# A change to a kernel

A Trainium2 kernel in raw Bass. Each change is traced through the code before it is run; then its result is given, and at the end why.

## The inputs

From the reference program:

~~~python
kernel_name = 'mk_gps_d2_gnn_r8_571f91'
~~~

The reference program's inputs, by name, type and shape:

~~~text
x: float32 [6250, 256]
src: int32 [206250]
dst: int32 [206250]
L0_gnn_Wq: float32 [256, 256]
L0_gnn_bq: float32 [256]
L0_gnn_Wk: float32 [256, 256]
L0_gnn_bk: float32 [256]
L0_gnn_Wv: float32 [256, 256]
L0_gnn_bv: float32 [256]
L0_gnn_Wo: float32 [256, 256]
L0_gnn_bo: float32 [256]
L0_mix_W_qkv: float32 [256, 768]
L0_mix_b_qkv: float32 [768]
L0_mix_W_out: float32 [256, 256]
L0_mix_b_out: float32 [256]
L0_ffn_W1: float32 [256, 1024]
L0_ffn_b1: float32 [1024]
L0_ffn_Wg: float32 [1024, 8]
L0_ffn_bg: float32 [8]
L0_ffn_Wd: float32 [8, 1024, 256]
L0_ffn_bd: float32 [8, 256]
L1_gnn_W_left: float32 [512, 256]
L1_gnn_b_left: float32 [256]
L1_gnn_W_right: float32 [256, 256]
L1_mix_Wq: float32 [256, 256]
L1_mix_bq: float32 [256]
L1_mix_Wk: float32 [256, 256]
L1_mix_bk: float32 [256]
L1_mix_Wv: float32 [256, 256]
L1_mix_bv: float32 [256]
L1_mix_Wfc: float32 [256, 256]
L1_mix_bfc: float32 [256]
L1_ffn_W_gat: float32 [256, 16]
L1_ffn_att_src: float32 [4, 4]
L1_ffn_att_dst: float32 [4, 4]
L1_ffn_b_gat: float32 [16]
L1_ffn_ln_gamma: float32 [16]
L1_ffn_ln_beta: float32 [16]
L1_ffn_W1: float32 [4, 256, 512]
L1_ffn_b1: float32 [4, 512]
L1_ffn_W2: float32 [4, 512, 256]
L1_ffn_b2: float32 [4, 256]
L1_ffn_edge_index: int32 [2, 131072]
~~~

## The kernel

This version passes the check below. Parts that the changes do not touch are left out, as marked.

~~~python
from contextlib import ExitStack
import numpy as np
import concourse.bass as bass
from concourse import mybir
ALU = mybir.AluOpType
ACT = mybir.ActivationFunctionType
F32 = mybir.dt.float32
BF16 = mybir.dt.bfloat16
I32 = mybir.dt.int32
AX = mybir.AxisListType
P = 128
N = 6250
C = 256
NT = 50
# ... lines 15 to 25 left out
def after_dma(eng, sem, t, per=1):
    wait_reg(eng, sem, (t + 1 + PRIME) * (16 * per))
def loaded(eng, sem, t, s, per=1, slots=2):
    wait_reg(eng, sem, (t - s) * (16 * per // slots) + 16 * per)
class Chain:
    def __init__(self, eng, sem, per):
        self.eng, self.sem, self.per = eng, sem, per
# ... lines 33 to 66 left out
def semaphores(nc, c, before="", after=""):
    held = []
    def sem(name):
        held.append(nc.alloc_semaphore(before + name + after))
        return held[-1]
# ... lines 72 to 80 left out
def row_of(ap):
    return ap.rearrange("(a n) -> a n", a=1)
def prime(sp, sems, dma_sems=()):
# ... lines 84 to 93 left out
        sem = semaphores(nc, c)
# ... lines 95 to 141 left out
BLK = 13
LA = 1612
NBA = LA // BLK
HEADS = 8
DK = C // HEADS
NSUP = 806
STEP = 2 * P
NSTEP = 856
SC = 7
NSP = SC * P
CS = 8
CT = 2 * CS
NCH = NSTEP // CS
TW = 3 * P + 1
D33 = DK + 1
VW = HEADS * D33
KW = C + VW
class LaneLists:
# ... lines 160 to 164 left out
        sb = lambda name, shape, dt=F32: c.enter_context(nc.sbuf_tensor("l_" + name, shape, dt))
# ... lines 166 to 173 left out
        self.same_done, self.kept = sem("l_same_done"), sem("l_kept")
# ... lines 175 to 182 left out
    def keep(self, sp):
        sp.wait_ge(self.in_done, 64)
        sp.wait_ge(self.same_done, 1)
        sp.dma_start(self.k.SRCL, self.k.srci[:]).then_inc(self.kept, 16)
        sp.dma_start(self.k.SAMEL, self.k.same[:]).then_inc(self.kept, 16)
        sp.wait_ge(self.kept, 32)
# ... lines 189 to 191 left out
    def dve_start(self, dve):
        k, dstf = self.k, self.dstf
        link = self.link = Chain(dve, self.dve_done, None)
# ... lines 195 to 202 left out
        dve.tensor_tensor(k.same[:, 1:LA], dstf[:, 1:LA], dstf[:, 0:LA - 1], ALU.is_equal).then_inc(self.same_done, 1)
# ... lines 204 to 225 left out
def project_nodes(nc, k, w):
    W3 = 6 * C
    with ExitStack() as c:
        sb = lambda name, shape, dt=F32: c.enter_context(nc.sbuf_tensor(name, shape, dt))
        sem = semaphores(nc, c)
# ... lines 231 to 268 left out
        q2_done, acc_done = sem("q2_done"), sem("acc_done")
# ... lines 270 to 273 left out
        tiles = [var_ready, rstd_ready, xn_done, xT_ps, xT_sb, proj_done, evac_done, mean_done, sq_done,
# ... lines 275 to 301 left out
        def _(sp):
# ... lines 303 to 307 left out
            for tile, src, o, n in [(braw, w["L0_gnn_bq"], 0, C), (braw, w["L0_gnn_bk"], C, C), (braw, w["L0_gnn_bv"], 2 * C, C),
                                    (bcat, w["L0_mix_b_qkv"], 3 * C, 3 * C)]:
                sp.dma_start(tile[:, o:o + n], src.partition_broadcast(P)).then_inc(w_in, 16)
# ... lines 311 to 339 left out
        def _(dve):
# ... lines 341 to 388 left out
            dve.tensor_copy(bcat[:, 0:3 * C].rearrange("p (g h d) -> p g h d", g=3, h=HEADS), by_head(braw[:])).then_inc(w_turned, 1)
# ... lines 390 to 398 left out
            dve.tensor_scalar(cn[:], cr[:], 1e-12, float(np.sqrt(N)), ALU.max, ALU.mult).then_inc(fin, 1)
# ... lines 400 to 406 left out
        def _(act):
            step = Chain(act, act_step, 2)
            def head(t, s):
                after(act, xT_ps, t)
                after(act, proj_done, t - 1)
                act.activation(xT[:], psT[:], ACT.Copy).then_inc(xT_sb, 1)
# ... lines 413 to 426 left out
        def _(pe):
# ... lines 428 to 442 left out
            def tail(t, s, fill):
# ... lines 444 to 451 left out
                last.then_inc(acc_done, 1)
# ... lines 453 to 464 left out
def rank_nodes(nc, k, cnt, nt, length, start, pos_i, inc_i, tag):
    with ExitStack() as c:
        sb = lambda name, shape, dt=F32: c.enter_context(nc.sbuf_tensor(name + tag, shape, dt))
        sem = semaphores(nc, c, after=tag)
# ... lines 469 to 473 left out
        psA = c.enter_context(nc.psum_tensor("psA" + tag, [P, 512], F32))
        psB = c.enter_context(nc.psum_tensor("psB" + tag, [P, 512], F32))
        summed, step = sem("summed"), sem("rank_step")
# ... lines 477 to 505 left out
def at(eng, sem, c, per, i):
    v = c * per + i + 1
    if not isinstance(v, int) or v > 0:
        wait_reg(eng, sem, v)
def plan_steps(nc, k, w):
    with ExitStack() as c:
        sb = lambda name, shape, dt=F32: c.enter_context(nc.sbuf_tensor("p_" + name, shape, dt))
        sem = semaphores(nc, c, before="p_")
# ... lines 514 to 521 left out
        a_i, bsc_i = sb("a_i", [P, SC], I32), sb("bsc_i", [P, SC], I32)
        bsr, first = sb("bsr", [1, NSP]), sb("first", [1, NSP])
        ls, ld = sb("ls", [P, SC, STEP], I32), sb("ld", [P, SC, STEP], I32)
        lsf, ldf, rel = (sb(x, [P, SC, STEP]) for x in ("lsf", "ldf", "rel"))
# ... lines 526 to 528 left out
        flg = sb("flg", [P, SC, 2, 4])
        turned = sb("turned", [P, NSP, 2])
        turned_i = sb("turned_i", [P, NSP, 2], I32)
        psA = c.enter_context(nc.psum_tensor("p_psA", [P, 512], F32))
# ... lines 533 to 540 stand in the diff
        TT = 2 * NSP
        def on_steps(ap):
            return ap.rearrange("(c p) -> p c", p=P)
        def on_tiles(ap):
            return ap.rearrange("(c p g) -> p c g", p=P, g=2)
        @block.sync
        def _(sp):
# ... lines 548 to 550 left out
            sp.dma_start(row_of(k.SRCP[EA:NSUP * STEP]), pad[:, 0, :]).then_inc(copied, 16)
            sp.dma_start(row_of(k.DSTP[EA:NSUP * STEP]), pad[:, 1, :]).then_inc(copied, 16)
            sp.dma_start(row_of(k.DLAST[0:1]), none[:]).then_inc(ends_out, 16)
            sp.dma_start(row_of(k.DFIRST[TT:TT + 1]), none[:]).then_inc(ends_out, 16)
            sp.wait_ge(b_done, 2)
            sp.dma_start(on_steps(k.STEPB), bsc[:], allow_slow_non_contiguous=True).then_inc(steps_out, 16)
            sp.dma_start(on_steps(k.STEPI), bsc_i[:], allow_slow_non_contiguous=True).then_inc(steps_out, 16)
            sp.wait_ge(steps_out, 32)
            sp.dma_start(bsr[:], row_of(k.STEPB)).then_inc(steps_in, 16)
            sp.dma_start(k.step_i[:], row_of(k.STEPI)).then_inc(steps_in, 16)
            sp.wait_ge(ends_done, 2)
            sp.dma_start(on_tiles(k.DFIRST[0:TT]), df[:], allow_slow_non_contiguous=True).then_inc(ends_out, 16)
            sp.dma_start(on_tiles(k.DLAST[1:TT + 1]), dz[:], allow_slow_non_contiguous=True).then_inc(ends_out, 16)
# ... lines 564 to 571 stand in the diff
            sp.wait_ge(flags_done, 1)
            sp.dma_start(k.FLG.rearrange("(c p g) f -> p c (g f)", p=P, g=2), flg[:].rearrange("p c g f -> p c (g f)")).then_inc(kept, 16)
# ... lines 574 to 580 stand in the diff
            pool.memset(pad[:, 1, :], N).then_inc(padded, 1)
            pool.memset(none[:], -7.0).then_inc(padded, 1)
            pool.iota(sidx_i[:], [[P, SC]], 0, 1).then_inc(padded, 1)
            pool.memset(T3[:, :, 0:1], -BIG).then_inc(padded, 1)
# ... lines 585 to 587 left out
            for lst, tab in ((ld, k.DSTP), (ls, k.SRCP)):
                for j in range(SC):
                    pool.indirect_dma_start(lst[:, j, :], None, tab.rearrange("(a b) -> a b", b=STEP),
                                            bass.IndirectOffsetOnAxis(ap=a_i[:, j:j + 1], axis=0)).then_inc(gathered, 16)
        @block.tensor
        def _(pe):
            pe.matmul(psA[:, 0:NT], k.ones[:], k.cnt[:], start=True, stop=True).then_inc(summed, 1)
            for r in range(2):
                pe.wait_ge(lists_done, 1 + 2 * r)
                if r:
                    pe.wait_ge(turn_sb, 1)
                for i in range(2 * SC):
                    table = rel if r == 0 else lsf
# ... lines 601 to 603 left out
        def _(dve):
# ... lines 605 to 624 left out
            link(dve.tensor_tensor(cmp[:], sidx[:].unsqueeze(2).to_broadcast([P, SC, NT]),
                                   TI[:].unsqueeze(1).to_broadcast([P, SC, NT]), ALU.is_ge))
            link(dve.tensor_reduce(bs[:], cmp[:], AX.X, ALU.add))
            link(dve.tensor_tensor(cmp[:], cmp[:], dl[:].unsqueeze(1).to_broadcast([P, SC, NT]), ALU.mult))
            link(dve.tensor_reduce(xs[:], cmp[:], AX.X, ALU.add))
            link(dve.tensor_tensor(a[:], sidx[:], xs[:], ALU.subtract))
            dve.tensor_scalar(a_i[:], a[:], float(NSUP - 1), None, ALU.min).then_inc(a_done, 1)
            dve.tensor_scalar(bsc[:], bs[:], float(NT - 1), None, ALU.min).then_inc(b_done, 1)
            dve.wait_ge(b_done, 1)
# ... lines 634 to 641 stand in the diff
            dve.tensor_copy(df[:].rearrange("p c g -> p (c g)"), d[:, :, 0]).then_inc(ends_done, 1)
            dve.tensor_copy(dz[:].rearrange("p c g -> p (c g)"), d[:, :, P - 1]).then_inc(ends_done, 1)
            for j in range(SC):
                last = dve.tensor_scalar(rel[:, j, :], ldf[:, j, :], b128[:, j:j + 1], None, ALU.subtract)
            last.then_inc(lists_done, 1)
            dve.wait_ge(lists_done, 1)
# ... lines 648 to 651 left out
            dve.tensor_scalar(T3[:, :, P + 1:TW], T3[:, :, P + 1:TW], -BIG, None, ALU.mult).then_inc(lists_done, 1)
            dve.tensor_copy(lsf[:], ls[:]).then_inc(lists_done, 1)
# ... lines 654 to 664 left out
            dve.tensor_scalar(flg[:, :, :, 3], both[:], -1.0, None, ALU.add).then_inc(flags_done, 1)
# ... lines 666 to 674 left out
def window_masks(nc, k):
    with ExitStack() as c:
        sb = lambda name, shape, dt=F32: c.enter_context(nc.sbuf_tensor("wm_" + name, shape, dt))
        sem = semaphores(nc, c, before="wm_")
# ... lines 679 to 681 left out
        made, step = sem("made"), sem("step")
        block = c.enter_context(nc.Block())
        @block.gpsimd
        def _(pool):
            pool.iota(col_i[:], [[1, P]], 0, 0).then_inc(made, 1)
            pool.iota(part_i[:], [[1, 1]], 0, 1).then_inc(made, 1)
        @block.vector
        def _(dve):
            link = Chain(dve, step, None)
            link.start_once()
            dve.wait_ge(made, 2)
            link(dve.tensor_scalar(low_i[:], part_i[:], HEADS - 1, None, ALU.bitwise_and))
            link(dve.tensor_scalar(part_i[:], part_i[:], 3, None, ALU.logical_shift_right))
            link(dve.tensor_scalar(col_i[:], col_i[:], HEADS - 1, None, ALU.bitwise_and))
            link(dve.tensor_copy(low[:], low_i[:]))
            link(dve.tensor_copy(high[:], part_i[:]))
            link(dve.tensor_copy(colh[:], col_i[:]))
            link(dve.tensor_scalar(k.selh[:], k.iota[:, 0:HEADS], low[:, 0:1], None, ALU.is_equal))
            link(dve.tensor_scalar(k.maskj[:], k.iota[:, 0:CT], high[:, 0:1], None, ALU.is_equal))
            link(dve.tensor_scalar(k.selT[:], colh[0:HEADS, :], k.part[0:HEADS, 0:1], None, ALU.is_equal))
# ... lines 702 to 708 stand in the diff
        kv = sb("kv", [P, 2, CT, KW])
        oht = sb("oht", [P, 2, CT * P])
        oh = k.hold[:, 0:2 * CT * P].rearrange("p (s t n) -> p s t n", s=2, t=CT)
        t3 = k.hold[:, 2 * CT * P:2 * CT * P + 2 * TW].rearrange("p (s f) -> p s f", s=2)
# ... lines 713 to 719 stand in the diff
        R, E = (sb(n, [P, P]) for n in ("R", "E"))
        rhs1 = sb("rhs1", [P, 2, CT])
        xs, ys, rhs2 = sb("xs", [HEADS, CT + 1]), sb("ys", [HEADS, CT + 1]), sb("rhs2", [HEADS, 2, CT])
        junk, inr = sb("junk", [P, 2, CT]), sb("inr", [P, 2])
        fd, fx, gm, ohrow = sb("fd", [HEADS, 1]), sb("fx", [HEADS, 1]), sb("gm", [HEADS, HEADS]), sb("ohrow", [HEADS, P])
        psQ = c.enter_context(nc.psum_tensor("e_psQ", [P, 2, 4, C], F32))
        psA = c.enter_context(nc.psum_tensor("e_psA", [P, 2, 512], F32))
        psX = c.enter_context(nc.psum_tensor("e_psX", [P, 512], F32))
# ... lines 728 to 742 stand in the diff
        def chunks(eng, body):
            body(0, 0)
            body(1, 1)
            with eng.Fori(1, (NCH - 3) // 2) as j:
# ... lines 747 to 749 left out
                body(i, i % 2)
        def first_of(i):
            return isinstance(i, int) and i == 0
        def last_of(i):
# ... lines 754 to 763 stand in the diff
            def ahead(i, s):
                at(sp, q_ps, i - 2, 4, 3)
                sp.dma_start(oht[:, s, :], k.REL.rearrange("s e -> (s e)")[bass.ds(i * CT * P, CT * P)].partition_broadcast(P))\
# ... lines 767 to 781 stand in the diff
            def body(i, s):
                if inside(i + 2):
                    ahead(i + 2, s)
                if inside(i + 1):
                    behind(i + 1, 1 - s)
# ... lines 787 to 793 stand in the diff
                for g in range(4):
                    at(pool, agg_ps, i - 2, CS, 2 * g + 1)
                    for t in range(4 * g, 4 * g + 4):
                        pool.indirect_dma_start(kv[:, s, t, :], None, k.KV,
                                                bass.IndirectOffsetOnAxis(ap=idx[:, s, t:t + 1], axis=0)).then_inc(kv_in[s][g], 16)
# ... lines 799 to 833 stand in the diff
                                     acc[:, bass.ds(b[t // 2 % 4] + 1, 1), 0:C].rearrange("p a n -> p (a n)"), start=True, stop=True)
                last.then_inc(q_ps, 1)
            def turn_scores(i):
# ... lines 837 to 851 stand in the diff
                if g % 2 == 0:
                    b = windows(mybir.EngineType.PE, 2 * g, 4)
                expand(0, 0, g, b)
            turn_scores(0)
            b = windows(mybir.EngineType.PE, CS, 4)
            expand(1, 1, 0, b)
            expand(1, 1, 1, b)
            def body(i, s):
                more = inside(i + 1)
# ... lines 861 to 877 stand in the diff
                at(pe, pv_done, i - 1, 4, 3)
                pe.transpose(psP[:, 0:P], E[:], k.ident[:]).then_inc(p_ps, 1)
                if inside(i + 2):
                    b = windows(mybir.EngineType.PE, i * CS + 2 * CS, 4)
                    expand(i + 2, s, 0, b)
# ... lines 883 to 896 stand in the diff
            dve.memset(xs[:], -BIG).then_inc(set_done, 1)
            dve.memset(ys[:], -BIG).then_inc(set_done, 1)
            dve.wait_ge(set_done, 2)
            link = Chain(dve, x_step, LINKS)
            def score(i, s, g):
                tiles = slice(4 * g, 4 * g + 4)
                loaded(dve, kv_in[s][g], i, s, per=4)
                at(dve, q_ps, i, 4, g)
                dve.tensor_tensor(kv[:, s, tiles, 0:C], psQ[:, g % 2], kv[:, s, tiles, 0:C], ALU.mult).then_inc(mul_done, 1)
                at(dve, mul_done, i, 4, g)
                dve.tensor_reduce(S[:, tiles, :], kv[:, s, tiles, 0:C].rearrange("p t (h d) -> p t h d", h=HEADS), AX.X, ALU.add)\
                    .then_inc(s_done, 1)
            def scans(i, s):
# ... lines 910 to 913 left out
                dve.tensor_tensor(rhs1[:], k.maskj[:].unsqueeze(1).to_broadcast([P, 2, CT]),
                                  FL[:, P - 1:P + 1].unsqueeze(2).to_broadcast([P, 2, CT]), ALU.mult).then_inc(x1_done, 1)
            def carries(i, s):
# ... lines 917 to 921 left out
                dve.tensor_tensor(rhs2[:, 1, :], ys[:, 1:CT + 1], flg[:, s, 1:CT + 1, 0], ALU.add).then_inc(x2_done, 1)
# ... lines 923 to 939 left out
            def weigh(i, s, g):
                tiles = slice(4 * g, 4 * g + 4)
                v = kv[:, s, tiles, C:KW].rearrange("p t (h d) -> p t h d", h=HEADS)
                if g == 0:
                    at(dve, p_ps, i, 1, 0)
                p = psP[:, 4 * g * HEADS:(4 * g + 4) * HEADS].rearrange("p (t h) -> p t h", h=HEADS)\
                    .unsqueeze(3).to_broadcast([P, 4, HEADS, D33])
                dve.tensor_tensor(v, p, v, ALU.mult).then_inc(pv_done, 1)
            def correct(i, b):
                at(dve, fac_ps, i, 1, 0)
# ... lines 950 to 991 stand in the diff
                weigh(i, s, 0)
                correct(i, b)
# ... lines 994 to 1007 stand in the diff
    with ExitStack() as c:
        sb = lambda name, shape, dt=F32: c.enter_context(nc.sbuf_tensor(name + tag, shape, dt))
        sem = semaphores(nc, c, after=tag)
# ... lines 1011 to 1017 left out
        ends_in, step, exp_done, spread, turned, joined, stored, pool_set = (sem("j_" + n) for n in (
# ... lines 1019 to 1023 left out
        def _(sp):
            sp.dma_start(ends[:], table.rearrange("(p i) f -> p i f", i=length)[:, length - 1, :]).then_inc(ends_in, 16)
# ... lines 1026 to 1037 left out
        def _(dve):
            link = Chain(dve, step, None)
            link.start_once()
            dve.tensor_scalar(diag[:], k.ident[:], last_node, None, ALU.mult).then_inc(diag_done, 1)
# ... lines 1042 to 1046 left out
            for h in range(heads):
                if H:
                    m = D1 * H + h
                    dve.tensor_scalar(diag[:], k.ident[:], ends[:, m:m + 1], None, ALU.mult).then_inc(diag_done, 1)
# ... lines 1051 to 1055 left out
                    dve.wait_ge(exp_done, h + 1)
# ... lines 1057 to 1067 left out
        def _(act):
            if H:
                for h in range(H):
                    act.wait_ge(x_done, h + 1)
                    act.activation(X[:], X[:], ACT.Exp, scale=scale).then_inc(exp_done, 1)
        @block.tensor
        def _(pe):
            pe.wait_ge(diag_done, 1)
            pe.matmul(ps[:, 0:P], k.ones[:], diag[:], start=True, stop=True).then_inc(spread, 1)
            for h in range(heads):
                if H:
                    pe.wait_ge(diag_done, h + 2)
                    pe.matmul(ps[:, 0:P], k.ones[:], diag[:], start=True, stop=True).then_inc(spread, 1)
                pe.wait_ge(wm_done, h + 1)
                pe.transpose(psW[:, 0:P], X[:], k.ident[:]).then_inc(turned, 1)
# ... lines 1083 to 1088 left out
TG = EG // P
HG = 64
LG = EG // P + HG
HE = 4
SB = 8
class GatCount:
# ... lines 1095 to 1098 left out
        sb = lambda name, shape, dt=F32: c.enter_context(nc.sbuf_tensor("c_" + name, shape, dt))
# ... lines 1100 to 1127 left out
    def dve_start(self, dve):
        k, nat, nat_i, tmp_i = self.k, self.nat, self.nat_i, self.tmp_i
        link = self.link = Chain(dve, self.setup, None)
        link.start_once()
        dve.wait_ge(self.nat_in, 32)
        dve.tensor_scalar(nat[:, 0, :], nat_i[:, 0, :], float(N - 1), None, ALU.min).then_inc(self.nat_done, 1)
# ... lines 1134 to 1153 left out
def attention_output(nc, k, w):
    with ExitStack() as c:
        sb = lambda name, shape, dt=F32: c.enter_context(nc.sbuf_tensor("b_" + name, shape, dt))
        sem = semaphores(nc, c, before="b_")
        wo, wout = sb("wo", [P, KC, C]), sb("wout", [P, KC, C])
        bias, bias2 = sb("bias", [P, C]), sb("bias2", [P, C])
# ... lines 1160 to 1169 left out
        step, z_done, att_done, ps_T, sb_T, ps_O, xb_done, out_done = (sem(n) for n in (
            "step", "z_done", "att_done", "ps_T", "sb_T", "ps_O", "xb_done", "out_done"))
        count = GatCount(nc, k, w, c, sem)
# ... lines 1173 to 1175 left out
        def _(sp):
# ... lines 1177 to 1180 left out
            sp.dma_start(bias[:], w["L0_mix_b_out"].partition_broadcast(P)).then_inc(w_in, 16)
            sp.dma_start(bias2[:], w["L0_gnn_bo"].partition_broadcast(P)).then_inc(w_in, 16)
# ... lines 1183 to 1194 left out
        def _(dve):
            link = Chain(dve, step, None)
            link.start_once()
            def attend(t, s):
# ... lines 1199 to 1201 left out
                dve.tensor_tensor(att[:, s, :].rearrange("p (d h) -> p h d", h=HEADS), v, r, ALU.mult).then_inc(att_done, 1)
            def finish(t, s, first=False):
# ... lines 1204 to 1207 left out
                dve.tensor_tensor(xo[:, s, :], xt[:, s, :], bias[:], ALU.add).then_inc(xb_done, 1)
# ... lines 1209 to 1233 left out
        def _(act):
            def body(t, s):
                after(act, ps_T, t)
                after(act, ps_O, t - 2)
                act.activation(aT[:, s], psT[:, 0:6], ACT.Copy).then_inc(sb_T, 1)
# ... lines 1239 to 1267 left out
        sb = lambda name, shape, dt=F32: c.enter_context(nc.sbuf_tensor("o_" + name, shape, dt))
# ... lines 1269 to 1271 left out
        self.oht = sb("oht", [P, 2, SB, P])
# ... lines 1273 to 1316 left out
        link = Chain(dve, self.setup, None)
# ... lines 1318 to 1411 left out
GT = 5
# ... lines 1413 to 1417 left out
def routed_ffn(nc, k, w, second, x_in_dram, x_out_dram):
    EX = 4 if second else 8
# ... lines 1420 to 1422 left out
    with ExitStack() as c:
        sb = lambda name, shape, dt=F32: c.enter_context(nc.sbuf_tensor(name + tag, shape, dt))
        sem = semaphores(nc, c, after=tag)
# ... lines 1426 to 1436 left out
        if not second:
            wg, bg = sb("wg", [P, MH, EX]), sb("bg", [P, EX])
            L, X8, oh, cand = (sb(n, [P, GT, EX]) for n in ("L", "X8", "oh", "cand"))
# ... lines 1440 to 1534 left out
        def _(dve):
# ... lines 1536 to 1580 left out
            def body(g, s, more):
# ... lines 1582 to 1586 left out
                for i in range(GT):
                    acc = xg[:, s, i, :]
# ... lines 1589 to 1616 left out
        def _(act):
            act.wait_ge(w_in, 16 * (16 if second else 20))
            def body(g, s, more):
# ... lines 1620 to 1625 left out
                for m in range(MH):
                    if sort and m in breaks:
                        sort.act_step(act, *slot(g, breaks.index(m)))
                    for h in range(2):
                        after_step(act, hp_done, g, HS, 2 * m + h)
                        act.activation(H[:, m, h * HALF:(h + 1) * HALF], psH[:, h, 0:HALF], ACT.Gelu,
                                       bias=b1[:, m:m + 1]).then_inc(h_done, 1)
# ... lines 1633 to 1694 left out
def normed_nodes(nc, k, w):
    CA = C + 1
    with ExitStack() as c:
        sb = lambda name, shape, dt=F32: c.enter_context(nc.sbuf_tensor("n_" + name, shape, dt))
        sem = semaphores(nc, c, before="n_")
# ... lines 1700 to 1706 left out
        set_done, var_ready, rstd_ready, xn_done, xm_done, acc_done, stored, ln_step, fin = (sem(n) for n in (
# ... lines 1708 to 1778 left out
def fold_second_layer(nc, k, w):
    CA = C + 1
    with ExitStack() as c:
        sb = lambda name, shape, dt=F32: c.enter_context(nc.sbuf_tensor("g_" + name, shape, dt))
        sem = semaphores(nc, c, before="g_")
# ... lines 1784 to 1799 left out
        w_in, iota_done, step, turned, turned_sb, mm, mm_sb = (sem(n) for n in (
# ... lines 1801 to 1893 left out
SLE = 4
def edge_sums(nc, k):
    with ExitStack() as c:
        sb = lambda name, shape, dt=F32: c.enter_context(nc.sbuf_tensor("s_" + name, shape, dt))
        sem = semaphores(nc, c, before="s_")
        idx = sb("idx", [P, SLE, BLK], I32)
# ... lines 1900 to 1902 left out
        idx_in = [sem(f"idx_in{s}") for s in range(SLE)]
        x_in = [sem(f"x_in{s}") for s in range(SLE)]
        stored = [sem(f"stored{s}") for s in range(SLE)]
        step, sums_done, set_done, carried = sem("step"), sem("sums_done"), sem("set_done"), sem("carried")
# ... lines 1907 to 1964 left out
def second_layer_nodes(nc, k, w):
    with ExitStack() as c:
        sb = lambda name, shape, dt=F32: c.enter_context(nc.sbuf_tensor("m_" + name, shape, dt))
        sem = semaphores(nc, c, before="m_")
        idx = sb("idx", [P, 2, 2], I32)
# ... lines 1970 to 1987 left out
        stored_x, stored_g, ln_step, step = sem("stored_x"), sem("stored_g"), sem("ln_step"), sem("step")
# ... lines 1989 to 2007 left out
        def _(pool):
            def gather(t, s):
                after(pool, idx_done, t)
                after(pool, hn_done, t - 2)
                for i, tab in enumerate((k.PS, k.INS)):
                    pool.indirect_dma_start(r[:, s, i, :], None, tab,
                                            bass.IndirectOffsetOnAxis(ap=idx[:, s, i:i + 1], axis=0)).then_inc(r_in[s], 16)
# ... lines 2015 to 2019 left out
        def _(dve):
# ... lines 2021 to 2026 left out
            def index(t, s):
# ... lines 2028 to 2030 left out
                dve.tensor_copy(idx[:, s, 1:2], k.inc_i[:, bass.ds(t, 1)]).then_inc(idx_done, 1)
            def body(t, s):
# ... lines 2033 to 2037 left out
                dve.tensor_scalar(hn[:], rsum[:], rc[:, bass.ds(t, 1)], None, ALU.mult).then_inc(hn_done, 1)
# ... lines 2039 to 2066 left out
        def _(act):
            def body(t, s):
                after(act, ps_T, t)
                after(act, ps_O, t - 1)
                act.activation(hT[:], psT[:], ACT.Copy).then_inc(sb_T, 1)
                after(act, ps_U, t)
                after(act, ps_G, t - 1)
                act.activation(yT[:], psU[:], ACT.Copy).then_inc(sb_U, 1)
# ... lines 2075 to 2103 left out
def gat_edges(nc, k):
    GB = 16
    R = 24
    with ExitStack() as c:
        sb = lambda name, shape, dt=F32: c.enter_context(nc.sbuf_tensor("t_" + name, shape, dt))
        sem = semaphores(nc, c, before="t_")
# ... lines 2110 to 2113 left out
        same, bias = sb("same", [P, LG]), sb("bias", [P, LG])
        gn = sb("gn", [P, NT, R])
        gr = sb("gr", [P, 2, GB, R])
        idx = sb("idx", [P, 2, GB], I32)
        first_f, first_i, g0 = sb("first_f", [P, 1]), sb("first_i", [P, 1], I32), sb("g0", [P, R])
        sd_in, gn_in, zeroed, zero_st, placed, z_in, first_done, g0_in, moved, idx_done, step, e_done, x_done, p_done, stored = (
            sem(n) for n in ("sd_in", "gn_in", "zeroed", "zero_st", "placed", "z_in", "first_done", "g0_in", "moved",
# ... lines 2121 to 2126 left out
        def _(sp):
# ... lines 2128 to 2130 left out
            sp.wait_ge(zeroed, 1)
# ... lines 2132 to 2139 left out
        def _(pool):
            pool.memset(z[:], 0.0).then_inc(zeroed, 1)
# ... lines 2142 to 2146 left out
            pool.wait_ge(first_done, 1)
            pool.indirect_dma_start(g0[:], None, k.G, bass.IndirectOffsetOnAxis(ap=first_i[:], axis=0)).then_inc(g0_in, 16)
            def gather(b, s):
                after(pool, idx_done, b)
                after(pool, moved, b - 2)
                for j in range(GB):
                    pool.indirect_dma_start(gr[:, s, j, :], None, k.G,
                                            bass.IndirectOffsetOnAxis(ap=idx[:, s, j:j + 1], axis=0)).then_inc(g_in[s], 16)
            ring(pool, gather, n=nb)
        @block.vector
        def _(dve):
# ... lines 2158 to 2167 left out
            dve.tensor_copy(first_i[:], first_f[:]).then_inc(first_done, 1)
            def index(b, s):
                dve.tensor_copy(idx[:, s, :], sd[:, bass.ds(b * GB, GB), 0]).then_inc(idx_done, 1)
            def move(b, s):
                loaded(dve, g_in[s], b, s, per=GB)
                dve.tensor_copy(g[:, bass.ds(b * GB, GB), :], gr[:, s]).then_inc(moved, 1)
# ... lines 2174 to 2215 left out
def gat_gates(nc, k, w):
    R = 24
    with ExitStack() as c:
        sb = lambda name, shape, dt=F32: c.enter_context(nc.sbuf_tensor("h_" + name, shape, dt))
        sem = semaphores(nc, c, before="h_")
# ... lines 2221 to 2231 left out
        v_in, r_in, step, d_done, d_exp, var_done, rstd_done, x_done, x_exp = (sem(n) for n in (
# ... lines 2233 to 2235 left out
        def _(sp):
            for i, n in enumerate(("L1_ffn_b_gat", "L1_ffn_ln_gamma", "L1_ffn_ln_beta")):
                sp.dma_start(vec[:, i, :], w[n].partition_broadcast(P)).then_inc(v_in, 16)
# ... lines 2239 to 2310 left out
def program(nc, w, out, scratch):
    k = Core()
    with ExitStack() as c:
        sb = lambda name, shape, dt=F32: c.enter_context(nc.sbuf_tensor(name, shape, dt))
        k.ident, k.ones = sb("ident", [P, P]), sb("ones", [P, P])
# ... lines 2316 to 2327 left out
        k.STEPB, k.STEPI, k.FIRST = scratch("STEPB", [NSP]), scratch("STEPI", [NSP], I32), scratch("FIRST", [NSP])
        k.DLAST, k.DFIRST = scratch("DLAST", [2 * NSP + 1]), scratch("DFIRST", [2 * NSP + 1])
        k.SRCL, k.SAMEL = scratch("SRCL", [P, LA], I32), scratch("SAMEL", [P, LA])
        k.first, k.last = sb("first", [P, 1]), sb("last", [P, 1])
# ... lines 2332 to 2343 left out
        k.SD, k.ZD = scratch("SD", [P * LG, 2], I32), scratch("ZD", [P * LG, HE])
        k.PG, k.ING = scratch("PG", [P * LG, 24]), scratch("ING", [P + 1, 24])
        constants(nc, k, w["x"])
        with ExitStack() as ca:
            lane = lambda name, dt: ca.enter_context(nc.sbuf_tensor(name, [P, LA], dt))
            k.srci, k.dsti, k.same = lane("srci", I32), lane("dsti", I32), lane("same", F32)
            project_nodes(nc, k, w)
            rank_nodes(nc, k, k.cnt[:], NT, LA, k.start[:], k.pos_i[:], k.inc_i[:], "_a")
        with ExitStack() as cg:
            k.hold = cg.enter_context(nc.sbuf_tensor("hold", [P, 5 * TG], F32))
# ... lines 2354 to 2362 stand in the diff
                    window_masks(nc, k)
                    edge_attention(nc, k, w)
                attention_output(nc, k, w)
            rank_nodes(nc, k, k.cnt2[:], HG, LG, k.start2[:], k.pos2_i[:], k.inc2_i[:], "_g")
            routed_ffn(nc, k, w, False, k.X1, k.X2)
        with ExitStack() as ca:
            lane = lambda name, dt: ca.enter_context(nc.sbuf_tensor(name, [P, LA], dt))
            k.srci, k.same = lane("srci2", I32), lane("same2", F32)
# ... lines 2371 to 2397 left out
~~~

## The check

Each version is built for the chip and then run in the instruction-level simulator with its race detector on. The run must end, and the outputs must be finite and agree with the reference within bounds. A version can fail by a data race, a semaphore race, a deadlock, NaN or inf, wrong values, a read of memory that it has not written, or a refusal by the build. The simulator fills memory that was never written with NaN and refuses most reads of bytes that still belong to an earlier tile.

## Change 1, to the kernel above

~~~diff
--- before.py
+++ after.py
@@ -533,8 +533,8 @@
         psS = c.enter_context(nc.psum_tensor("p_psS", [P, 4, 4, P], F32))
         padded, copied, summed, step, a_done, b_done = (sem(x) for x in (
             "padded", "copied", "summed", "step", "a_done", "b_done"))
-        gathered, steps_out, steps_in, first_done, lists_done, ends_done = (sem(x) for x in (
-            "gathered", "steps_out", "steps_in", "first_done", "lists_done", "ends_done"))
+        gathered, steps_out, steps_in, lists_done, ends_done = (sem(x) for x in (
+            "gathered", "steps_out", "steps_in", "lists_done", "ends_done"))
         ends_out, ends_in, flags_done, turn_ps, turn_sb, kept = (sem(x) for x in (
             "ends_out", "ends_in", "flags_done", "turn_ps", "turn_sb", "kept"))
         block = c.enter_context(nc.Block())
@@ -564,8 +564,6 @@
             sp.wait_ge(ends_out, 64)
             sp.dma_start(pl[:], on_tiles(k.DLAST[0:TT]), allow_slow_non_contiguous=True).then_inc(ends_in, 16)
             sp.dma_start(nf[:], on_tiles(k.DFIRST[1:TT + 1]), allow_slow_non_contiguous=True).then_inc(ends_in, 16)
-            sp.wait_ge(first_done, 2)
-            sp.dma_start(row_of(k.FIRST), first[:]).then_inc(kept, 16)
             sp.wait_ge(lists_done, 2)
             sp.dma_start(k.REL.rearrange("(c p) e -> p c e", p=P), rel[:]).then_inc(kept, 16)
             sp.dma_start(k.T3D.rearrange("(c p g) f -> p c (g f)", p=P, g=2), T3[:].rearrange("p (c g) f -> p c (g f)", g=2)).then_inc(kept, 16)
@@ -574,7 +572,7 @@
             sp.wait_ge(turn_sb, 2)
             sp.dma_start(k.SRCI, turned_i[:].rearrange("p s g -> p (s g)")).then_inc(kept, 16)
             sp.dma_start(k.RELT, turned[:].rearrange("p s g -> p (s g)")).then_inc(kept, 16)
-            sp.wait_ge(kept, 16 * 6)
+            sp.wait_ge(kept, 16 * 5)
         @block.gpsimd
         def _(pool):
             pool.memset(pad[:, 0, :], 0).then_inc(padded, 1)
@@ -634,8 +632,10 @@
             dve.tensor_copy(bsc_i[:], bsc[:]).then_inc(b_done, 1)
             link(dve.tensor_scalar(b128[:], bs[:], float(P), None, ALU.mult))
             dve.wait_ge(steps_in, 32)
-            dve.memset(first[:, 0:1], 0.0).then_inc(first_done, 1)
-            dve.tensor_tensor(first[:, 1:NSP], bsr[:, 1:NSP], bsr[:, 0:NSP - 1], ALU.is_equal).then_inc(first_done, 1)
+            dve.memset(first[:, 0:1], 0.0)
+            link(dve.tensor_tensor(first[:, 1:NSP], bsr[:, 1:NSP], bsr[:, 0:NSP - 1], ALU.is_equal))
+            link(dve.scalar_tensor_tensor(out=first[:], in0=bsr[:], scalar=float(-NT - 1), in1=first[:], op0=ALU.add, op1=ALU.mult))
+            link(dve.tensor_scalar(k.step_r[:], first[:], float(NT + 1), None, ALU.add))
             dve.wait_ge(gathered, 16 * 2 * SC)
             link(dve.tensor_copy(ldf[:], ld[:]))
             d = ldf[:].rearrange("p c (g e) -> p (c g) e", e=P)
@@ -702,7 +702,7 @@
             link(dve.tensor_scalar(k.negpart[:], k.part[:], -1.0, None, ALU.mult))
 def edge_attention(nc, k, w):
     scale = float(DK) ** -0.5
-    LINKS = 11
+    LINKS = 10
     with ExitStack() as c:
         sb = lambda name, shape, dt=F32: c.enter_context(nc.sbuf_tensor("e_" + name, shape, dt))
         sem = semaphores(nc, c, before="e_")
@@ -713,7 +713,6 @@
         flg = sb("flg", [HEADS, 2, CT + 1, 4])
         idx = sb("idx", [P, 2, CT], I32)
         relt = sb("relt", [P, 2, CT])
-        first = sb("first", [P, 2, CS])
         S = sb("S", [P, CT, HEADS])
         FL = sb("FL", [P, 2 * P])
         F, L = FL[:, 0:P], FL[:, P:2 * P]
@@ -728,15 +727,15 @@
         psP = c.enter_context(nc.psum_tensor("e_psP", [P, 512], F32))
         ST, M1, M2, FAC = psX[:, 0:P], psX[0:HEADS, P:P + 2 * CT], psX[:, 2 * P:2 * P + 2 * CT], psX[:, 3 * P:3 * P + HEADS]
         set_done, table_in, q_in, zeroed = sem("set_done"), sem("table_in"), sem("q_in"), sem("zeroed")
-        rel_in, t3_in, flg_in, idx_in, relt_in, first_in = ([sem(f"{n}_in{s}") for s in range(2)] for n in (
-            "rel", "t3", "flg", "idx", "relt", "first"))
+        rel_in, t3_in, flg_in, idx_in, relt_in = ([sem(f"{n}_in{s}") for s in range(2)] for n in (
+            "rel", "t3", "flg", "idx", "relt"))
         kv_in = [[sem(f"kv_in{s}_{g}") for g in range(4)] for s in range(2)]
         q_ps, st_ps, m1_ps, m2_ps, p_ps, fac_ps, agg_ps = (sem(n) for n in (
             "q_ps", "st_ps", "m1_ps", "m2_ps", "p_ps", "fac_ps", "agg_ps"))
         mul_done, s_done, x1_done, x2_done, x3_done, g_done, pv_done, acc_done = (sem(n) for n in (
             "mul_done", "s_done", "x1_done", "x2_done", "x3_done", "g_done", "pv_done", "acc_done"))
-        exp_done, oht_done, oh_done, oht_abs, oh_abs = (sem(n) for n in (
-            "exp_done", "oht_done", "oh_done", "oht_abs", "oh_abs"))
+        exp_done, oht_done, oh_done, oht_abs, oh_abs, fac_done = (sem(n) for n in (
+            "exp_done", "oht_done", "oh_done", "oht_abs", "oh_abs", "fac_done"))
         x_step = sem("x_step")
         block = c.enter_context(nc.Block())
         acc = k.QA
@@ -754,10 +753,10 @@
             return isinstance(i, int) and i == NCH - 1
         def inside(i):
             return not isinstance(i, int) or i < NCH
-        def windows(engine, first, n):
+        def windows(engine, first, n, table=k.step_i):
             return nc.values_load_multi_w_load_instructions(
-                k.step_i[0:1, bass.ds(first, n)], engines=[engine], min_val=0, max_val=NT - 1,
-                skip_runtime_bounds_check_because="the table holds the window of each step, made as min(count, NT - 1)")[1]
+                table[0:1, bass.ds(first, n)], engines=[engine], min_val=0, max_val=NT + 1 if table is k.step_r else NT - 1,
+                skip_runtime_bounds_check_because="the tables hold the window of each step, min(count, NT - 1), or NT + 1")[1]
         @block.sync
         def _(sp):
             sp.dma_start(acc[:, 1:NT + 1, 0:C], k.Q.rearrange("(t p) c -> p t c", p=P)).then_inc(q_in, 16)
@@ -767,15 +766,13 @@
                     .then_inc(rel_in[s], 16)
                 at(sp, s_done, i - 2, 4, 3)
                 sp.dma_start(idx[:, s, :], k.SRCI[:, bass.ds(i * CT, CT)]).then_inc(idx_in[s], 16)
-                at(sp, oh_done, i - 2, 1, 0)
+                at(sp, oh_done, i - 2, 2, 1)
                 sp.dma_start(relt[:, s, :], k.RELT[:, bass.ds(i * CT, CT)]).then_inc(relt_in[s], 16)
             def behind(i, s):
                 at(sp, x3_done, i - 2, 1, 0)
                 sp.dma_start(t3[:, s, :], k.T3D[bass.ds(i * CT, CT), :].unsqueeze(1).to_broadcast([CT, HEADS, TW])).then_inc(t3_in[s], 16)
                 sp.dma_start(flg[:, s].rearrange("p t f -> p (t f)"),
                              k.FLG.rearrange("t f -> (t f)")[bass.ds(i * CT * 4, (CT + 1) * 4)].partition_broadcast(HEADS)).then_inc(flg_in[s], 16)
-                at(sp, acc_done, i - 2, CS, CS - 1)
-                sp.dma_start(first[:, s, :], k.FIRST[bass.ds(i * CS, CS)].partition_broadcast(P)).then_inc(first_in[s], 16)
             ahead(0, 0)
             ahead(1, 1)
             behind(0, 0)
@@ -787,7 +784,7 @@
             chunks(sp, body)
         @block.gpsimd
         def _(pool):
-            pool.memset(acc[:, 0, :], 0.0).then_inc(zeroed, 1)
+            pool.memset(acc[:, NT + 1, :], 0.0).then_inc(zeroed, 1)
             pool.memset(acc[:, 1:NT + 1, C:VW], 0.0).then_inc(zeroed, 1)
             def gather(i, s):
                 loaded(pool, idx_in[s], i, s)
@@ -799,35 +796,86 @@
             chunks(pool, gather)
         @block.scalar
         def _(act):
-            def mask_nodes(i, s):
-                loaded(act, rel_in[s], i, s)
-                act.activation(oht[:, s, :], oht[:, s, :], ACT.Abs, bias=k.negpart[:, 0:1]).then_inc(oht_abs, 1)
-                at(act, oht_abs, i, 1, 0)
-                act.activation(oht[:, s, :], oht[:, s, :], ACT.Relu, bias=k.ones[:, 0:1], scale=-1.0).then_inc(oht_done, 1)
-            def mask_edges(i, s):
-                loaded(act, relt_in[s], i, s)
-                at(act, agg_ps, i - 2, CS, CS - 1)
-                for t in range(CT):
+            HT = CT * P // 2
+            def far_nodes(i, s, h):
+                if h == 0:
+                    loaded(act, rel_in[s], i, s)
+                o = oht[:, s, h * HT:(h + 1) * HT]
+                act.activation(o, o, ACT.Abs, bias=k.negpart[:, 0:1]).then_inc(oht_abs, 1)
+            def mask_nodes(i, s, h):
+                at(act, oht_abs, i, 2, h)
+                o = oht[:, s, h * HT:(h + 1) * HT]
+                act.activation(o, o, ACT.Relu, bias=k.ones[:, 0:1], scale=-1.0).then_inc(oht_done, 1)
+            def far_edges(i, s, tiles):
+                if tiles[0] == 0:
+                    loaded(act, relt_in[s], i, s)
+                    at(act, agg_ps, i - 2, CS, CS - 1)
+                for t in tiles:
                     last = act.activation(oh[:, s, t, :], k.iota[:], ACT.Abs, bias=relt[:, s, t:t + 1])
-                last.then_inc(oh_abs, 1)
-                at(act, oh_abs, i, 1, 0)
-                act.activation(oh[:, s], oh[:, s], ACT.Relu, bias=k.ones[:, 0:1], scale=-1.0).then_inc(oh_done, 1)
-            mask_nodes(0, 0)
-            mask_edges(0, 0)
-            mask_nodes(1, 1)
+                if tiles[-1] % (CT // 2) == CT // 2 - 1:
+                    last.then_inc(oh_abs, 1)
+            def mask_edges(i, s, h):
+                at(act, oh_abs, i, 2, h)
+                o = oh[:, s, h * CS:(h + 1) * CS]
+                act.activation(o, o, ACT.Relu, bias=k.ones[:, 0:1], scale=-1.0).then_inc(oh_done, 1)
+            def keep(i, u, b):
+                at(act, agg_ps, i, CS, u)
+                act.activation(acc[:, bass.ds(b[u], 1), :].rearrange("p a n -> p (a n)"), psA[:, u % 2, 0:VW], ACT.Copy)\
+                    .then_inc(acc_done, 1)
+            for i in range(2):
+                for h in range(2):
+                    far_nodes(i, i, h)
+                for h in range(2):
+                    mask_nodes(i, i, h)
+                if i == 0:
+                    far_edges(0, 0, range(0, CT // 2))
+                    far_edges(0, 0, range(CT // 2, CT))
+                    for h in range(2):
+                        mask_edges(0, 0, h)
             def body(i, s):
-                if inside(i + 2):
-                    mask_nodes(i + 2, s)
+                more, most, old = inside(i + 1), inside(i + 2), not first_of(i)
+                if old:
+                    b = windows(mybir.EngineType.Activation, i * CS - CS, CS + 4)
+                    before, b = b[0:CS], b[CS:]
+                else:
+                    b = windows(mybir.EngineType.Activation, 0, 4)
+                for h in range(2):
+                    if old:
+                        keep(i - 1, 2 + h, before)
+                    if most:
+                        far_nodes(i + 2, s, h)
+                for h in range(2):
+                    if old:
+                        keep(i - 1, 4 + h, before)
+                    if most:
+                        mask_nodes(i + 2, s, h)
+                if more:
+                    far_edges(i + 1, 1 - s, range(0, 3))
+                for h in range(2):
+                    if old:
+                        keep(i - 1, 6 + h, before)
+                    if more:
+                        far_edges(i + 1, 1 - s, range(3 + 2 * h, 5 + 2 * h))
                 at(act, x3_done, i, 1, 0)
                 act.activation(E[:], R[:], ACT.Exp, scale=scale)
                 act.activation(fx[:], fd[:], ACT.Exp, scale=scale).then_inc(exp_done, 1)
-                if inside(i + 1):
-                    mask_edges(i + 1, 1 - s)
+                if more:
+                    far_edges(i + 1, 1 - s, range(7, 8))
+                    far_edges(i + 1, 1 - s, range(8, CT))
+                for h in range(2):
+                    keep(i, h, b)
+                    if more:
+                        mask_edges(i + 1, 1 - s, h)
+                if last_of(i):
+                    b = windows(mybir.EngineType.Activation, i * CS, CS)
+                    for u in range(2, CS):
+                        keep(i, u, b)
+                    at(act, acc_done, i, CS, CS - 1)
             chunks(act, body)
         @block.tensor
         def _(pe):
             def expand(i, s, g, b):
-                at(pe, oht_done, i, 1, 0)
+                at(pe, oht_done, i, 2, g // 2)
                 at(pe, mul_done, i, 4, g - 2)
                 for t in range(4 * g, 4 * g + 4):
                     last = pe.matmul(psQ[:, g % 2, t % 4, :], oht[:, s, t * P:(t + 1) * P],
@@ -837,15 +885,19 @@
                 at(pe, s_done, i, 4, 3)
                 at(pe, x3_done, i - 1, 1, 0)
                 pe.transpose(ST, S[:].rearrange("p t h -> p (t h)"), k.ident[:]).then_inc(st_ps, 1)
-            def sums(i, s, g):
+            def sums(i, s, g, r):
                 at(pe, pv_done, i, 4, g)
-                if g == 0:
-                    at(pe, oh_done, i, 1, 0)
+                if g % 2 == 0:
+                    at(pe, oh_done, i, 2, g // 2)
                 for u in (2 * g, 2 * g + 1):
                     at(pe, acc_done, i, CS, u - 2)
                     pe.matmul(psA[:, u % 2, 0:VW], oh[:, s, 2 * u, :], kv[:, s, 2 * u, C:KW], start=True, stop=False)
-                    pe.matmul(psA[:, u % 2, 0:VW], oh[:, s, 2 * u + 1, :], kv[:, s, 2 * u + 1, C:KW], start=False, stop=True)\
-                        .then_inc(agg_ps, 1)
+                    pe.matmul(psA[:, u % 2, 0:VW], oh[:, s, 2 * u + 1, :], kv[:, s, 2 * u + 1, C:KW], start=False, stop=False)
+                    at(pe, acc_done, i, CS, u - 1)
+                    if u == 0:
+                        at(pe, fac_done, i, 1, 0)
+                    pe.matmul(psA[:, u % 2, 0:VW], k.ident[:], acc[:, bass.ds(r[u % 4], 1), :].rearrange("p a n -> p (a n)"),
+                              start=False, stop=True).then_inc(agg_ps, 1)
             pe.wait_ge(q_in, 16)
             pe.wait_ge(zeroed, 2)
             for g in range(4):
@@ -861,17 +913,18 @@
                 if more:
                     b = windows(mybir.EngineType.PE, i * CS + CS + 4, 4)
                 if not first_of(i):
-                    sums(i - 1, 1 - s, 1)
+                    sums(i - 1, 1 - s, 1, windows(mybir.EngineType.PE, i * CS - CS, 4, k.step_r))
                 at(pe, x1_done, i, 1, 0)
                 pe.matmul(M1, k.selh[:], rhs1[:].rearrange("p a t -> p (a t)"), start=True, stop=True).then_inc(m1_ps, 1)
                 if not first_of(i):
-                    sums(i - 1, 1 - s, 2)
+                    r = windows(mybir.EngineType.PE, i * CS - CS + 4, 4, k.step_r)
+                    sums(i - 1, 1 - s, 2, r)
                 if more:
                     expand(i + 1, 1 - s, 2, b)
                 at(pe, x2_done, i, 1, 0)
                 pe.matmul(M2, k.selT[:], rhs2[:].rearrange("p a t -> p (a t)"), start=True, stop=True).then_inc(m2_ps, 1)
                 if not first_of(i):
-                    sums(i - 1, 1 - s, 3)
+                    sums(i - 1, 1 - s, 3, r)
                 if more:
                     expand(i + 1, 1 - s, 3, b)
                 at(pe, exp_done, i, 1, 0)
@@ -883,14 +936,14 @@
                 at(pe, g_done, i, 1, 0)
                 pe.matmul(FAC, k.ones[0:1, :], k.ones[0:1, 0:HEADS], start=True, stop=False)
                 pe.matmul(FAC, ohrow[:], gm[:], start=False, stop=True).then_inc(fac_ps, 1)
-                sums(i, s, 0)
+                sums(i, s, 0, windows(mybir.EngineType.PE, i * CS, 4, k.step_r))
                 if more:
                     turn_scores(i + 1)
                 if inside(i + 2):
                     expand(i + 2, s, 1, b)
                 if last_of(i):
                     for g in range(1, 4):
-                        sums(i, s, g)
+                        sums(i, s, g, windows(mybir.EngineType.PE, i * CS + g // 2 * 4, 4, k.step_r))
             chunks(pe, body)
         @block.vector
         def _(dve):
@@ -950,42 +1003,24 @@
                 if not isinstance(i, int) or i:
                     at(dve, acc_done, i - 1, CS, CS - 1)
                 row = acc[:, bass.ds(b[0], 1), :].rearrange("p a (h d) -> p (a h) d", h=HEADS)
-                link(dve.tensor_tensor(row, row, FAC.unsqueeze(2).to_broadcast([P, HEADS, D33]), ALU.mult))
-            def add(i, s, g, b):
-                if g == 0:
-                    loaded(dve, first_in[s], i, s)
-                for u in (2 * g, 2 * g + 1):
-                    row = acc[:, bass.ds(b[u], 1), :].rearrange("p a n -> p (a n)")
-                    at(dve, agg_ps, i, CS, u)
-                    at(dve, acc_done, i, CS, u - 1)
-                    dve.scalar_tensor_tensor(out=row, in0=row, scalar=first[:, s, u:u + 1], in1=psA[:, u % 2, 0:VW],
-                                             op0=ALU.mult, op1=ALU.add).then_inc(acc_done, 1)
+                dve.tensor_tensor(row, row, FAC.unsqueeze(2).to_broadcast([P, HEADS, D33]), ALU.mult).then_inc(fac_done, 1)
             for g in range(4):
                 score(0, 0, g)
             def body(i, s):
                 link.start(i)
                 more, old = inside(i + 1), not first_of(i)
-                if old:
-                    b = windows(mybir.EngineType.DVE, i * CS - CS, 2 * CS)
-                    before, b = b[0:CS], b[CS:]
-                else:
-                    b = windows(mybir.EngineType.DVE, 0, CS)
+                b = windows(mybir.EngineType.DVE, i * CS, 1)
                 if old:
                     weigh(i - 1, 1 - s, 2)
                 scans(i, s)
-                if old:
-                    add(i - 1, 1 - s, 1, before)
                 if more:
                     score(i + 1, 1 - s, 0)
                 carries(i, s)
                 if old:
                     weigh(i - 1, 1 - s, 3)
-                    add(i - 1, 1 - s, 2, before)
                 if more:
                     score(i + 1, 1 - s, 1)
                 maxima(i, s)
-                if old:
-                    add(i - 1, 1 - s, 3, before)
                 if more:
                     score(i + 1, 1 - s, 2)
                 rescale(i)
@@ -994,14 +1029,10 @@
                 weigh(i, s, 1)
                 if more:
                     score(i + 1, 1 - s, 3)
-                add(i, s, 0, b)
                 link.end()
                 if last_of(i):
-                    for g in range(1, 4):
-                        if g > 1:
-                            weigh(i, s, g)
-                        add(i, s, g, b)
-                    at(dve, acc_done, i, CS, CS - 1)
+                    weigh(i, s, 2)
+                    weigh(i, s, 3)
             chunks(dve, body)
 def join_lanes(nc, k, table, length, last_node, first_node, H, D1, scale, incoming, tag):
     W = (D1 + 1) * H if H else D1
@@ -2354,9 +2385,9 @@
             k.lo, k.hi, k.dcol = (k.hold[:, i * TG:(i + 1) * TG] for i in range(3))
             k.pair = k.hold[:, 3 * TG:5 * TG].bitcast(I32).rearrange("p (t i) -> p t i", i=2)
             with ExitStack() as ce:
-                k.QA = ce.enter_context(nc.sbuf_tensor("QA", [P, NT + 1, VW], F32))
+                k.QA = ce.enter_context(nc.sbuf_tensor("QA", [P, NT + 2, VW], F32))
                 with ExitStack() as cw:
-                    k.step_i = cw.enter_context(nc.sbuf_tensor("step_i", [1, NSP], I32))
+                    k.step_i, k.step_r = (cw.enter_context(nc.sbuf_tensor(n, [1, NSP], I32)) for n in ("step_i", "step_r"))
                     k.selh, k.maskj, k.selT, k.negpart = (cw.enter_context(nc.sbuf_tensor(n, s, F32)) for n, s in (
                         ("selh", [P, HEADS]), ("maskj", [P, CT]), ("selT", [HEADS, P]), ("negpart", [P, 1])))
                     plan_steps(nc, k, w)
~~~

### Trace

1. Hunks, in order.
 - `plan_steps`: drops `first_done`; drops the `FIRST` store; `kept` goes from 16 * 6 to 16 * 5.
 - DVE of `plan_steps`: builds `k.step_r` from `first` and `bsr`.
 - `LINKS` goes from 11 to 10; `first` and `first_in` go; `fac_done` is new.
 - `windows` gains a table argument.
 - SP: `oh_done` is counted 2 per chunk; the `first` load goes.
 - Pool: zeroes row NT + 1 of `acc` in place of row 0.
 - ACT: masks are split into halves, and `keep` copies `psA` to `acc`.
 - PE: `sums` adds an identity matmul that reads `acc`.
 - DVE: `add` goes; `correct` increments `fac_done`.
 - `k.QA` grows to NT + 2 rows; `k.step_r` is allocated.

2. `kept`: is 5 the right count? The printed stores left are FLG, REL, T3D, SRCI and RELT, so 80. It closes.

3. `step_r`: `first` is 1 where the window equals the previous one. `(bsr - 51) * first + 51` gives `bsr` for a repeat and 51 for a new window, with 51 at step 0. The memset of column 0 carries no increment, but the next DVE instruction's link covers it if DVE completes in its strict FIFO order. The values are small and exact in fp32. `max_val=NT + 1` admits 51, and QA has 52 rows. It closes.

4. `LINKS`: the old `correct` and its `link(...)` become a plain instruction with `fac_done`. One link fewer per chunk gives 10. It closes.

5. Row use. `expand` reads Q at `b + 1`, while accumulation uses row `b`. With b at most 49, Q occupies rows 1..50 and the zero row is 51. No overlap arises.

6. Row 0: who writes it now before the first read? The old `pool.memset(acc[:, 0, :], 0.0)` is gone. `correct(0, b)` runs without a condition, and with window 0 it multiplies `acc[:, 0, :]` in place by FAC. No printed line of this version writes that row earlier. The product is not consumed: step 0 has r = 51, so PE adds the zero row, and `keep(0, 0)` overwrites row 0 after `agg_ps`. So the values do not spread, but the read itself is of bytes not set by this version. Whether those bytes are unwritten or leftovers of earlier tensors depends on allocations partly left out. This stays an open fault.

7. PE `sums` counts. For u: wait `acc_done` for u - 2, two matmuls, wait `acc_done` for u - 1, then the identity matmul increments `agg_ps`. `at` waits for `c * per + i + 1`. Thus chunk 0, u = 7 needs `acc_done` ≥ 0 * 8 + 6 + 1 = 7 before its third matmul. `acc_done` is now incremented only in `keep`, on ACT, one per step. So `agg_ps` reaches 8 only after `keep(0, 6)` has completed.

8. ACT order at body 0. `old` is false, so there is no earlier chunk to keep. `far_edges(1, 1, range(0, 3))` has `tiles[0] == 0` and calls `at(act, agg_ps, -1, CS, CS - 1)`: v = -8 + 7 + 1 = 0, so no wait. The exponentials follow, then `keep(0, 0)` and `keep(0, 1)`, waiting on `agg_ps` 1 and 2. PE `sums(0, 0, 0, ...)` supplies these after `fac_done`. At the end `acc_done` is 2. Body 0 closes.

9. ACT order at body 1 (i = 1, s = 1, `more` true, `old` true):
 - `keep(0, 2)`, `far_nodes(3, 1, 0)`, `keep(0, 3)`, `far_nodes(3, 1, 1)`;
 - `keep(0, 4)`, `mask_nodes`, `keep(0, 5)`, `mask_nodes`;
 - `far_edges(2, 0, range(0, 3))`;
 - only then the loop with `keep(0, 6)` and `keep(0, 7)`.
 After `keep(0, 5)`, `acc_done` is 6.

10. Can the `far_edges` call there proceed? It runs `at(act, agg_ps, i - 2, CS, CS - 1)` with argument i = 2, so chunk 0: v = 0 * 8 + 7 + 1 = 8. ACT waits for `agg_ps` ≥ 8. PE in `sums(0, 0, 3, r)`: u = 6 needs `acc_done` ≥ 5 and then ≥ 6, both met, and `agg_ps` becomes 7. For u = 7, `at(pe, acc_done, 0, 8, 5)` needs 6, met; two matmuls issue; `at(pe, acc_done, 0, 8, 6)` needs 7. Only `keep(0, 6)` gives the seventh, and it stands behind ACT's wait in ACT's program. PE waits for ACT and ACT waits for PE.

11. Could some line break the cycle? `tiles[0] == 0` is true for `range(0, 3)`, so the wait is not skipped. DVE's old `add`, which incremented `acc_done` independently of ACT, is removed. `agg_ps` is incremented only by the third matmul. The Trainium skill describes each engine as having its own instruction stream and syncing with others only through semaphores, with ScalarE's queue strict FIFO, so `keep(0, 6)` cannot overtake the wait. The cycle holds on every schedule.

12. Other engines meanwhile: DVE, after `maxima` and `rescale` of chunk 1, is held in `correct(1, ...)` by `acc_done` ≥ 8; ACT never reaches the exponential of chunk 1, so `exp_done` does not advance. Nothing releases the pair.

13. Remaining places. The half counts `oht_done` (2, g // 2) and `oh_done` (2, 1) match the two increments per chunk. The `psA` banks alternate with u % 2, and PE waits for u - 2 before reuse. `far_edges` increments `oh_abs` at tiles 7 and 15, twice. Register windows `r[u % 4]` match bases 0 and 4. All close.

14. Weighing: the read of row 0 in chunk 0 is a fault whose value is overwritten, and its detection depends on what the bytes hold. The cycle of chunk 1 is certain: ACT at `agg_ps` ≥ 8 ahead of `keep(0, 6)`, and PE at `acc_done` ≥ 7. The forecast is a hang.

Verdict before the run: it deadlocks (chance of passing: 4 in 100).

### Result

The version read memory that it had not written, or went out of bounds.

~~~text
RuntimeError: Attempt to read data for sbuf tensor QA (id: 93) accessed memory that's potentially conflicting with
  - wcat (line 229, 
~~~

## Trying a fix

Step 6 names the read: `correct(0, b)` multiplies row 0 of `QA`, whose bytes still belong to `wcat`, line 229; the message is cut there. Row 0 needs its zeros and PE a count of 3. Steps 9 to 11 show a second fault, the wait ahead of `keep(0, 6)`, mended too.

~~~diff
--- before.py
+++ after.py
@@ -785,4 +785,5 @@
         @block.gpsimd
         def _(pool):
+            pool.memset(acc[:, 0, :], 0.0).then_inc(zeroed, 1)
             pool.memset(acc[:, NT + 1, :], 0.0).then_inc(zeroed, 1)
             pool.memset(acc[:, 1:NT + 1, C:VW], 0.0).then_inc(zeroed, 1)
@@ -850,11 +851,9 @@
                     if most:
                         mask_nodes(i + 2, s, h)
-                if more:
-                    far_edges(i + 1, 1 - s, range(0, 3))
                 for h in range(2):
                     if old:
                         keep(i - 1, 6 + h, before)
                     if more:
-                        far_edges(i + 1, 1 - s, range(3 + 2 * h, 5 + 2 * h))
+                        far_edges(i + 1, 1 - s, range(5 * h, 5 + 2 * h))
                 at(act, x3_done, i, 1, 0)
                 act.activation(E[:], R[:], ACT.Exp, scale=scale)
@@ -900,5 +899,5 @@
                               start=False, stop=True).then_inc(agg_ps, 1)
             pe.wait_ge(q_in, 16)
-            pe.wait_ge(zeroed, 2)
+            pe.wait_ge(zeroed, 3)
             for g in range(4):
                 if g % 2 == 0:
~~~

All rows of `QA` are written before PE passes `zeroed` at 3, and `correct` follows PE through `fac_ps`. `keep(0, 6)` now precedes ACT's wait for `agg_ps` ≥ 8, so PE gets `acc_done` 7 and can finish u = 7. The ranges still cover tiles 0 to 6 once. The risk left is a hidden race or a wrong link count in lines left out; no space is added. Chance of passing: 80 in 100.

The patched version passed the check.

The run confirms that the zeroed row 0, the count of 3 and the new order pass the check; none of the three hunks was tested alone, and the patched version was not run on a chip. The second fault rests on the printed code: the one failing run stopped at the read. For the check the patch cures the read. It gives up having tiles 0 to 2 of the next chunk ahead of `keep(i - 1, 6, before)`. A smaller `agg_ps` count for the early tiles would also fit the code, since each pair is read by one u.

## Why change 1 failed

The deciding rule is the check's own: most reads of bytes not yet written by their present owner, this VectorE read of row 0 among them, are refused, whether or not the result is used. Before the change `pool.memset(acc[:, 0, :], 0.0)` met it. For the second fault, a wait must not stand ahead of an increment that its own count depends on; DVE's `add` kept those increments off ACT. By the code the read alone would not spoil a chip run.

On a chip. Only the checker objects to this; by the code and the pages no harm to the result on a chip follows (not run).

The trace in hindsight. Step 14 went wrong. Step 6 had already found the cause, then left it as "an open fault", and step 14 wrote that "its detection depends on what the bytes hold". It does not: never-written bytes and another tensor's bytes both fail the check. Nor was the order compared. PE's `at(pe, fac_done, i, 1, 0)` at u = 0 needs `correct` of chunk 0 to finish, and the hang needs `keep(0, 5)`, which needs `agg_ps` from later steps. So the read strictly precedes the hang.

Steps 7 to 11 recount the second fault correctly.

Step 12 is false in its place: DVE cannot reach the `acc_done` wait of `correct` in chunk 1, since `weigh(i, s, 0)` comes before it and needs `p_ps`, which needs `exp_done`.

Step 5 is false in "No overlap arises": the accumulation rows 0 to 49 and the Q rows 1 to 50 share rows 1 to 49. Only the order of the windows, with `expand` ahead of `keep`, keeps the two uses apart.

To carry over. When a change drops an initialising memset, find every read of that row that can run before another write of it, even one whose result is overwritten, and when two faults are found, follow the waits to see which is reached first.
